# A change to a kernel

A Trainium2 kernel in raw Bass. Each change is traced through the code before it is run; then its result is given, and at the end why.

## The inputs

The reference program's inputs, by name, type and shape:

~~~text
x: float32 [6250, 256]
src: int32 [106250]
dst: int32 [106250]
L0_gnn_W_layer: float32 [256, 256]
L0_gnn_b_layer: float32 [256]
L0_gnn_w_a1: float32 [1, 256]
L0_gnn_b_a1: float32 [1]
L0_gnn_w_a2: float32 [1, 256]
L0_gnn_b_a2: float32 [1]
L0_mix_W_qkv: float32 [256, 768]
L0_mix_b_qkv: float32 [768]
L0_mix_W_out: float32 [256, 256]
L0_mix_b_out: float32 [256]
L0_ffn_router_w: float32 [8, 256]
L0_ffn_w1: float32 [8, 682, 256]
L0_ffn_w2: float32 [8, 256, 682]
L0_ffn_w3: float32 [8, 682, 256]
~~~

## The kernel

This version passes the check below. Parts that the changes do not touch are left out, as marked.

~~~python
from contextlib import ExitStack
import concourse.bass as bass
from concourse import mybir
ALU = mybir.AluOpType
ACT = mybir.ActivationFunctionType
AX = mybir.AxisListType
F32 = mybir.dt.float32
I32 = mybir.dt.int32
BF16 = mybir.dt.bfloat16
P = 128
N = 6250
C = 256
E = 106250
NT = 49
# ... lines 15 to 26 left out
NG = GT // G
# ... lines 28 to 30 left out
XR = 10
TW = C + 2
# ... lines 33 to 35 left out
FC = 6
FL = F - 5 * P
# ... lines 38 to 45 stand in the diff
    assert (E + NBK * 127) // P <= USED <= GT <= SW and 0 < REST <= G and ROWS6 < PAD0 and (2 * N + NE * 127) // P <= MT
    ctx = ExitStack()
    with ctx:
        def sem(name):
            return ctx.enter_context(nc.semaphore(name))
        psum_all = ctx.enter_context(nc.psum_tensor("psum", [P, 8 * 512], F32))
        def dram(name, shape, dt):
            return nc.dram_tensor(name, shape, dt).ap()
        table_d = dram("table", [DUMMY + 1, TW], F32)
# ... lines 55 to 61 stand in the diff
        at = {1: R1, 2: R2, 3: R3, 4: R4}
        ends = {1: R3, 2: R3, 3: R4, 4: 52900}
        def take(region, width, dt=F32, parts=P):
            a = at[region]
            at[region] += width
            assert at[region] <= ends[region], (region, dict(at))
            v = arena[0:parts, a:a + width]
            return v if dt == F32 else v.bitcast(dt)
# ... lines 70 to 72 left out
        ident, ones, before, iota = take(4, P), take(4, P), take(4, P), take(4, P)
        zeros = take(4, 2 * TW)
        iota_i = take(4, P, I32)
        a12 = take(4, 2 * NT)
# ... lines 77 to 89 stand in the diff
        same_b, ohb_b = key_t[:, 0:GT // 2].bitcast(BF16), key_t[:, GT // 2:GT].bitcast(BF16)
        row_f = take(1, SW)
        turn_t = [take(1, SW) for _ in range(2)]
# ... lines 93 to 112 left out
        at[2] = at[1]
        QK, VO, H0, ONE, A0 = 0, 2 * C, 3 * C, 4 * C, 4 * C + 1
        WW, HW = 4 * C + 3, C + 3
# ... lines 116 to 119 left out
        bias = take(2, WW)
        bias_parts = take(2, H0 // 2, BF16)
        ones_b = take(2, P // 2, BF16)
        at_p = at[2]
        psum = [psum_all[:, i * 512:(i + 1) * 512] for i in range(8)]
        s = {}
# ... lines 126 to 139 stand in the diff
            again[new] = (old_, NT)
        again["x2_ready"], again["mid_done"] = ("x2_ready", 0), ("mid_done", 0)
        def after(name, value):
            return value + again[name][1]
        def S(name):
            name = again.get(name, (name, 0))[0]
            if name not in s:
                s[name] = sem(name)
            return s[name]
        def due(value):
            return not isinstance(value, int) or value > 0
# ... lines 151 to 192 left out
        acc = arena[:, R1:R1 + ACC_W]
# ... lines 194 to 197 left out
        at[5], ends[5] = R3 + (NE - LATE) * 4 * F, R4
# ... lines 199 to 215 left out
        at[4] = a1t_at
        restart(2)
        MR = 8
        EARLY_HALVES = 4
        half = [arena[:, R3 - C * (j + 1):R3 - C * j] for j in range(MR)]
        xn2t = [arena[:, R3 - C * MR - C * (j + 1):R3 - C * MR - C * j] for j in range(2)]
        W2_EARLY = min(5, (R3 - C * (MR + 2) - R2) // (FC * C))
        rden = take(4, NT)
        st2 = [take(4, 6) for _ in range(2)]
# ... lines 225 to 252 stand in the diff
        PW = 11 * P
# ... lines 254 to 261 stand in the diff
        def tile_of(t, j):
            return t[j] if isinstance(j, int) else t[bass.ds(j, 1), :, :].rearrange("a p c -> (a p) c")
# ... lines 264 to 295 left out
        def first_sync(sp):
# ... lines 297 to 322 left out
            for i in range(BATCH, XR):
                load_x(i)
            sp.wait_ge(S("zeros_ready"), 1)
# ... lines 326 to 332 stand in the diff
                sp.wait_ge(S("xnt_ready"), i + 1)
                sp.dma_start(xnt_d[i], xnt[i % 3]).then_inc(S(f"xnt_out{i % 3}"), 16)
                if i + XR < NT:
# ... lines 336 to 342 left out
            for j in range(3):
                n = len(range(j, NT, 3))
# ... lines 345 to 351 stand in the diff
            pool.memset(above[:, 0:1], float(SW))
            pool.memset(above[:, NBK:NBK + 1], float(2 * (SW * P - E) - SW * P) / P)
            pool.memset(spread[:, :], 0.0).then_inc(S("iota_ready"), 1)
            pool.iota(lane_i[:, :], pattern=[[P, NT]], base=0, channel_multiplier=1).then_inc(S("pool_lanes"), 1)
            pool.memset(ident[:, :], 0.0)
            pool.memset(before[:, :], 1.0).then_inc(S("pool_set"), 1)
            pool.wait_ge(S("pool_set"), 1)
            pool.affine_select(out=ident[:, :], in_=ident[:, :], compare_op=ALU.not_equal, fill=1.0, base=0,
                               pattern=[[-1, P]], channel_multiplier=1)
            pool.affine_select(out=before[:, :], in_=before[:, :], compare_op=ALU.is_gt, fill=0.0, base=0,
                               pattern=[[1, P]], channel_multiplier=-1).then_inc(S("consts_ready"), 1)
# ... lines 363 to 369 left out
            pool.memset(wc[:, 0, ONE:ONE + 1], 0.0)
# ... lines 371 to 378 stand in the diff
        def first_tensor(pe):
            mm = nc.tensor.matmul
            wo = wout_sb.rearrange("p (k n) -> p k n", k=2)
            def fold():
                pe.wait_ge(S("weights_in"), 16 * 11)
# ... lines 384 to 727 left out
            v.tensor_copy(row_f[:, :], row_t[:, :]).then_inc(S("rows_ready"), 1)
# ... lines 729 to 912 left out
        def mix_tensor(pe):
            mm = nc.tensor.matmul
# ... lines 915 to 960 left out
        def tables_tensor(pe):
            mm = nc.tensor.matmul
# ... lines 963 to 985 left out
        def live(i, lag, n=NG):
            return not isinstance(i, int) or 0 <= i - lag < n
# ... lines 988 to 994 stand in the diff
                    if i == RING - 3:
                        pool.wait_ge(S("kw_done"), 1)
                    if due((i - RING + 1) * G):
                        pool.wait_ge(S("product_done"), (i - RING + 1) * G)
                    for q in range(REST if i == NG - 1 else G):
                        t = i * G + q
                        pool.indirect_dma_start(rows_in[j][:, q * TW:(q + 1) * TW], None, table_d[:, :],
                                                bass.IndirectOffsetOnAxis(ap=col_all[:, t:t + 1], axis=0))\
                            .then_inc(S(f"rows_in{j}"), 16)
            steady(pool, step, 0)
        def gather_tensor(pe):
            mm = nc.tensor.matmul
# ... lines 1007 to 1056 left out
        def gather_scalar(act):
# ... lines 1058 to 1062 left out
            def step(i, j, k):
                if live(i, 0):
# ... lines 1065 to 1067 left out
                    for q in range(G):
                        a(masked[j % 2][:, q * P:(q + 1) * P], hot[j][:, q * P:(q + 1) * P], ACT.Copy,
                          scale=a2s[j % 2][:, q:q + 1]).then_inc(S("masked_ready"), 1)
# ... lines 1071 to 1093 left out
        def gather_vector(dve):
# ... lines 1095 to 1118 left out
            def add(i, j, q, columns):
                if not live(i, 5):
                    return
                t = i - 5
                if t * G + q >= USED:
                    return
                if t == 0 and q == 0:
                    dve.wait_ge(S("acc_cleared"), 1)
                if q == 0:
                    dve.wait_ge(S("alpha_ready"), t + 1)
                dve.wait_ge(S("product_done"), t * G + q + 1)
                if due(t * G + q):
                    dve.wait_ge(S("acc_done"), t * G + q)
                here = acc[:, bass.ds(columns[q], C + 1)]
                v.scalar_tensor_tensor(here, here, alpha[(j - 5) % RING][:, q:q + 1], psum[4 + q][:, 0:C + 1],
                                       ALU.mult, ALU.add).then_inc(S("acc_done"), 1)
            def step(i, j, k):
# ... lines 1136 to 1149 left out
                if live(i, 5):
                    _, columns = nc.values_load_multi_w_load_instructions(
# ... lines 1152 to 1196 left out
                if live(i, 1):
# ... lines 1198 to 1208 left out
                    v.tensor_tensor(dm[:, :], dm0[:, :], same[:, ds(t * G, G)], ALU.mult).then_inc(S("dm_ready"), 1)
            steady(dve, step, 5)
        def pairs(eng, step, lag, n=NT):
            step(0, 0)
            step(1, 1)
            with eng.Fori(1, n // 2) as k:
                step(k * 2, 0)
# ... lines 1216 to 1230 stand in the diff
            def load_mix(m):
                sp.dma_start(mix_in[m % MS][:, 0:2 * C], mix_d[m]).then_inc(S(f"mix_in{m % MS}"), 16)
                sp.dma_start(mix_b[m % MS], x_tiles[m]).then_inc(S(f"mix_in{m % MS}"), 16)
            def load(i):
                j, k = slot_of(i)
                if k > 0:
                    sp.wait_ge(S(f"x2_out{j}"), after(f"x2_out{j}", 16 * k))
                    sp.wait_ge(S("xn2_ready"), i - MR + 1)
                sp.dma_start(half[j], half_d[i]).then_inc(S(f"half_in{j}"), 16)
            def weights(e):
                sp.dma_start(w2_sb[:, e * FC * C:(e + 1) * FC * C], w2[:, e * FC * C:(e + 1) * FC * C]).then_inc(S("w2_in"), 16)
# ... lines 1242 to 1250 left out
                    load_mix(m + MS)
# ... lines 1252 to 1257 stand in the diff
                j, k = slot_of(i)
                sp.wait_ge(S("x2_ready"), after("x2_ready", i + 1))
# ... lines 1260 to 1283 stand in the diff
            def turn(t):
                pe.wait_ge(S("xn2_ready"), t + 1)
                if t > 1:
                    pe.wait_ge(S("xn2t_ready"), after("xn2t_ready", t - 1))
                row = acc[:, t * TW:t * TW + C]
# ... lines 1289 to 1339 stand in the diff
            def step(ins):
                o(ins)
# ... lines 1342 to 1368 stand in the diff
                    step(v.tensor_reduce(best[:, :], H3, AX.X, ALU.max))
# ... lines 1370 to 1417 stand in the diff
                    dve.wait_ge(S(f"half_in{j}"), after(f"half_in{j}", k * 16 + 16))
                    v.scalar_tensor_tensor(half[j], acc[:, i * TW:i * TW + C], rden[:, i:i + 1], half[j], ALU.mult, ALU.add)\
                        .then_inc(S("x2_ready"), 1)
                if 0 <= u < NT:
                    dve.wait_ge(S("std2_ready"), u + 1)
                    v.reciprocal(rstd2[:, u:u + 1], std2[:, u:u + 1]).then_inc(S("rstd2_ready"), 1)
                if i < NT:
# ... lines 1425 to 1427 left out
                    v.bn_stats(st2[i % 2][:, :], half[j]).then_inc(S("st_done"), 1)
                if 0 <= u < NT:
                    dve.wait_ge(S("rstd2_ready"), u + 1)
                    v.scalar_tensor_tensor(shift2[:, u:u + 1], mv2[:, 2 * u:2 * u + 1], -1.0, rstd2[:, u:u + 1], ALU.mult, ALU.mult)\
                        .then_inc(S("norm2_ready"), 1)
# ... lines 1433 to 1498 stand in the diff
                nc.tensor.transpose(psum[7][:, P:C], xs[i % 2][:, P:C], ident[:, :]).then_inc(S("xs_turned"), 1)
            def product(to, i, weights):
# ... lines 1501 to 1543 left out
        def experts_scalar(act):
            a = nc.scalar.activation
            for b in range(2):
                a(gg[b][:, 5 * P:6 * P], zeros[:, 0:P], ACT.Copy).then_inc(S("gg_cleared"), 1)
            act.wait_ge(S("xs_turned"), after("xs_turned", 1))
            a(xst[0][:, :], psum[7][:, 0:C], ACT.Copy).then_inc(S("xst_ready"), 1)
            def weighted(i):
# ... lines 1551 to 1558 stand in the diff
                if i > 1:
                    act.wait_ge(S("silu"), 2 * (i - 1))
                a(sig[i % 2][:, 0:4 * P], gate_ps[:, :], ACT.Sigmoid).then_inc(S("gate_sig"), 1)
                act.wait_ge(S("mid_done"), after("mid_done", i + 1))
# ... lines 1563 to 1574 left out
        def experts_vector(dve):
# ... lines 1576 to 1578 left out
            def pick(i):
# ... lines 1580 to 1583 left out
                to = picked[i % 2].rearrange("p (k n) -> p k n", k=2)
                v.tensor_copy(to[:, :, 0:10 * P].rearrange("p k (m n) -> p k m n", m=2), of[:, :, :, FL:F])
                v.tensor_copy(to[:, :, 10 * P:PW].rearrange("p k (m n) -> p k m n", m=2), of[:, :, :, 0:P // 2])                    .then_inc(S("picked"), 1)
            pick(0)
            for i in range(MT):
                b = i % 2
                if i + 1 < MT:
                    pick(i + 1)
                gate_ps, mid_ps, up_ps = psum[3 * b], psum[3 * b + 1], psum[3 * b + 2]
                dve.wait_ge(S("gate_sig"), i + 1)
                v.tensor_tensor(silu[:, 0:4 * P], gate_ps[:, :], sig[b][:, 0:4 * P], ALU.mult).then_inc(S("silu"), 1)
                dve.wait_ge(S("mid_sig"), i + 1)
                v.tensor_tensor(silu[:, 4 * P:6 * P], mid_ps[:, 0:2 * P], sig[b][:, 4 * P:6 * P], ALU.mult)\
                    .then_inc(S("silu"), 1)
                dve.wait_ge(S("silu"), 2 * i + 2)
                if i > 1:
                    dve.wait_ge(S("y_done"), after("y_done", i - 1))
                v.tensor_tensor(gg[b][:, 4 * P:5 * P], mid_ps[:, 2 * P:3 * P], silu[:, 4 * P:5 * P], ALU.mult)
# ... lines 1602 to 1627 stand in the diff
        def _(sp):
            first_sync(sp)
# ... lines 1630 to 1643 stand in the diff
        @block.vector
        def _(dve):
# ... lines 1646 to 1656 left out
        def _(pe):
# ... lines 1658 to 1667 left out
        def _(act):
# ... lines 1669 to 1712 left out
~~~

## The check

Each version is built for the chip and then run in the instruction-level simulator with its race detector on. The run must end, and the outputs must be finite and agree with the reference within bounds. A version can fail by a data race, a semaphore race, a deadlock, NaN or inf, wrong values, a read of memory that it has not written, or a refusal by the build. The simulator fills memory that was never written with NaN and refuses most reads of bytes that still belong to an earlier tile. The race detector takes semaphore waits and drains, with what follows from them, as order. Queue order serves between TensorE's matmuls and transposes, except in the row-tile case below; on another engine it does not order a compute instruction's write after an earlier compute instruction's read, whatever the distance. It also counts as data races, when nothing orders them, two engines on one PSUM bank and 32-partition quadrant, reads included; two matmuls from different row tiles of one tiling mode into one bank and quadrant; and two Pool instructions in which different Q7 cores both read or both write the same 16 partitions, the cores being counted from each operand's start partition. A wait on an engine's compute instruction covers its earlier compute instructions. Most reads of SBUF or PSUM bytes last written under another tensor's name are refused, padding included.

## Change 1, to the kernel above

~~~diff
--- before.py
+++ after.py
@@ -38,8 +38,9 @@
 NE = 8
 LATE = 2
 MT = 105
-REGION = 50 * P
-RB = 7
+PAIRS = 2 * NT
+LEFT = 40
+HOT_RING = 10
 SLOPE = 0.01
 EPS = 1e-5
 def build(nc, x, src, dst, w_h, w_hT, b_h, w_a, b_a, w_qkv, w_vT, b_qkv, w_out, b_out, b_cols, w_router, w13, w2, out):
@@ -55,7 +56,8 @@
         mix_d = dram("mix_inputs", [NT, P, 2 * C], F32)
         q2t_d, xnt_d = mix_d[:, :, 0:C], mix_d[:, :, C:2 * C]
         half_d = xnt_d
-        xs_d = dram("expert_in", [NE * REGION + P, TW], F32)
+        xn_d = dram("normalised", [NT * P + 1, C], F32)
+        gate_d = dram("gates", [PAIRS * P + 1, 1], F32)
         ACC_W, W2_W, W13_W = NT * TW, NE * FC * C, NE * 2 * 2 * F
         R1, R2, R3, R4 = 0, ACC_W, ACC_W + W2_W, ACC_W + W2_W + W13_W
         arena = ctx.enter_context(nc.sbuf_tensor("arena", [P, 52900], F32))
@@ -77,13 +79,9 @@
         shift = take(4, 1)
         valid = take(4, NT)
         small = take(4, 64)
-        gate = take(4, 2 * NT)
-        pos_i = take(4, 2 * NT, I32)
+        gate = take(4, PAIRS)
         et_i, row_i = take(4, P, I32), take(4, P, I32)
-        zero_i = take(4, NE, I32)
         router = take(4, 2 * NE)
-        token_i = take(4, NT, I32)
-        spare_i, spare = take(4, 1, I32), take(4, 1)
         ohb, prod = arena[:, R1:R1 + GT], arena[:, R1 + GT:R1 + 2 * GT]
         row_t, col_t = take(1, SW, I32), take(1, SW, I32)
         key_t = take(1, SW, I32)
@@ -126,14 +124,22 @@
         again = {}
         for j in range(8):
             again[f"half_in{j}"] = (f"x_in{j}", 80)
-        again["xs_in0"], again["router_in"] = ("x_in8", 80), ("x_in9", 16 * len(range(9, NT, XR)))
+        again["router_in"] = ("x_in9", 16 * len(range(9, NT, XR)))
         for j in range(3):
             n = len(range(j, NT, 3))
             again[f"x2_out{j}"] = (f"h_out{j}", 16 * n)
             again[f"x2_out{j + 3}"] = (f"xnt_out{j}", 16 * n)
         again["x2_out6"], again["x2_out7"] = ("q2t_out0", 16 * len(range(0, NT, 3))), ("q2t_out1", 16 * len(range(1, NT, 3)))
-        again["xs_in1"] = ("q2t_out2", 16 * len(range(2, NT, 3)))
-        again["w2_in"], again["tails_in"] = ("weights_in", 16 * 11), ("edges_in", 96)
+        again["w2_in"] = ("weights_in", 16 * 11)
+        for new, old_ in (("names_ready", "iota_ready"), ("gates_turned", "consts_ready"), ("gates_lifted", "pool_lanes"),
+                          ("counts_added", "folded"), ("experts_turned", "ones_ready"), ("exps_ready", "zeros_ready"),
+                          ("exponents_ready", "spread_ready"), ("counts_ready", "hist_sums"), ("tiles_counted", "first_ready"),
+                          ("gates_ready", "rows_ready"), ("sources_ready", "edges_cleared"), ("places_ready", "pool_filled")):
+            again[new] = (old_, 1)
+        again["gates_out"] = ("edges_in", 96)
+        for new, old_ in (("hot_by_vector", "a12_ready"), ("hot_by_pool", "q2_ready"), ("hot_used", "k2_ready")):
+            again[new] = (old_, NT)
+        again["xn_out"], again["xn_left"] = ("x_in8", 80), ("q2t_out2", 16 * len(range(2, NT, 3)))
         for new, old_ in (("y_done", "h_done"), ("yo_ready", "h_taken"), ("gate_done", "qk_done"),
                           ("xs_turned", "q2_turned"), ("xst_ready", "q2t_ready"), ("up_done", "xn_turned"),
                           ("logits_done", "kn_ready"), ("xn2t_ready", "xnt_ready")):
@@ -225,28 +231,34 @@
         mv2 = take(4, 2 * NT)
         std2, rstd2, shift2 = take(4, NT), take(4, NT), take(4, NT)
         eps2 = take(4, 1)
-        gate2 = take(4, NT)
-        nidx, origin = take(4, NE), take(4, NE)
-        restarts = take(4, NE * 2 * RB)
-        top = take(4, 2 * RB)
-        hit, masked2 = take(4, RB * NE), take(4, RB * NE)
-        best = take(4, RB)
-        below = [take(4, RB * NE + RB) for _ in range(2)]
-        chosen = take(4, NE * 2 * RB)
-        ranks = take(4, NE * 2 * RB)
-        lane_count = take(4, NE)
-        running = [take(4, NE) for _ in range(2)]
+        nidx = take(4, NE)
+        lane_ends, lane_count = take(4, NE + 1), take(4, NE)
         offset = take(4, NE)
-        zsum, den2 = take(4, RB), take(4, RB)
-        pos_f = take(4, 2 * RB)
         etile_i = take(4, NE, I32)
-        etile, eend, estep = take(4, NE), take(4, NE), take(4, NE)
+        etile, eend, estart = take(4, NE), take(4, NE), take(4, NE)
+        passed, et_lane = take(4, NE), take(4, 1)
+        token_i, token = take(4, PAIRS, I32), take(4, PAIRS)
+        spare_i, spare = take(4, 1, I32), take(4, 1)
+        from_i, value_i = take(4, P, I32), take(4, P, I32)
+        slot_gate = [take(4, 1) for _ in range(4)]
         restart(1)
-        xs = [take(1, TW) for _ in range(2)]
-        slot_gate = [take(1, 1) for _ in range(2)]
-        unused = take(1, 1)
-        slot_row = [take(1, 1, I32) for _ in range(2)]
+        xs = [take(1, C) for _ in range(2)]
         xst = [take(1, C) for _ in range(2)]
+        before_experts = at[1]
+        top = take(1, PAIRS)
+        hit, masked2 = take(1, NT * NE), take(1, NT * NE)
+        best = take(1, NT)
+        below = take(1, NT * NE + NT)
+        chosen, ranks = take(1, NE * PAIRS), take(1, NE * PAIRS)
+        pos_f, pos_i = take(1, PAIRS), take(1, PAIRS, I32)
+        place_i, place = take(1, 2 * PAIRS, I32), take(1, 2 * PAIRS)
+        zsum, den2 = take(1, NT), take(1, NT)
+        twice, empty = take(1, MT), take(1, MT)
+        gate_t = take(1, P)
+        lane_hot = [take(1, 2 * P) for _ in range(HOT_RING)]
+        tile_hot = [take(1, 2 * MT) for _ in range(HOT_RING)]
+        assert at[1] <= R1 + LEFT * TW
+        at[1] = before_experts
         sig = [take(1, FC * P) for _ in range(2)]
         silu = take(1, FC * P)
         up_end = [take(1, P) for _ in range(2)]
@@ -254,8 +266,6 @@
         picked = [take(1, 2 * PW) for _ in range(2)]
         gg = [take(1, FC * P) for _ in range(2)]
         yo = [take(1, C) for _ in range(2)]
-        tcmp = psum_all[:, 0:P * NE]
-        ecount = take(4, P)
         w2_sb = arena[:, R2:R3]
         def ds(i, n=1):
             return slice(i, i + n) if isinstance(i, int) else bass.ds(i, n)
@@ -326,7 +336,8 @@
             sp.dma_start(table_d[DUMMY:DUMMY + 1, :], zeros[0:1, 0:TW]).then_inc(S("cleared"), 16)
             sp.dma_start(out[NT * P:, :], zeros[:, 0:C]).then_inc(S("cleared"), 16)
             table_tiles = table_d[0:NT * P, :].rearrange("(t p) c -> t p c", p=P)
-            sp.dma_start(xs_d[NE * REGION:NE * REGION + P, :], zeros[:, 0:TW]).then_inc(S("cleared"), 16)
+            sp.dma_start(xn_d[0:1, :], zeros[0:1, 0:C]).then_inc(S("cleared"), 16)
+            sp.dma_start(gate_d[0:1, :], zeros[0:1, 0:1]).then_inc(S("cleared"), 16)
             for i in range(NT):
                 sp.wait_ge(S("h_taken"), i + 1)
                 sp.dma_start(table_tiles[i], hb[i % 3][:, 0:TW]).then_inc(S(f"h_out{i % 3}"), 16)
@@ -345,7 +356,7 @@
                 sp.wait_ge(S(f"h_out{j}"), 16 * n)
                 sp.wait_ge(S(f"xnt_out{j}"), 16 * n)
                 sp.wait_ge(S(f"q2t_out{j}"), 16 * n)
-            sp.wait_ge(S("cleared"), 16 * 3)
+            sp.wait_ge(S("cleared"), 16 * 4)
         def first_pool(pool):
             pool.iota(iota_i[:, :], pattern=[[1, P]], base=0, channel_multiplier=0)
             pool.iota(lane_ci[:, :], pattern=[[1, 1]], base=0, channel_multiplier=1)
@@ -371,8 +382,6 @@
             pool.memset(wc[:, 1, ONE:ONE + 1], 0.0)
             pool.memset(bias[:, ONE:ONE + 1], 1.0).then_inc(S("pool_filled"), 1)
             pool.iota(tile_i[:, :], pattern=[[1, GT]], base=0, channel_multiplier=0)
-            pool.iota(token_i[:, :], pattern=[[P, NT]], base=1, channel_multiplier=1)
-            pool.iota(spare_i[:, :], pattern=[[P, 1]], base=NT * P + 1, channel_multiplier=1)
             for i in range(NT):
                 pool.wait_ge(S("h_taken"), i + 1)
                 pool.tensor_copy(a12[:, 2 * i:2 * i + 2], hb[i % 3][:, C + 1:C + 3]).then_inc(S("a12_ready"), 1)
@@ -988,7 +997,7 @@
         def gather_pool(pool):
             for j in range(3):
                 pool.wait_ge(S(f"h_out{j}"), 16 * len(range(j, NT, 3)))
-            pool.wait_ge(S("cleared"), 16 * 3)
+            pool.wait_ge(S("cleared"), 16 * 4)
             pool.wait_ge(S("cols_ready"), 1)
             def step(i, j, k):
                 if live(i, 0):
@@ -1216,15 +1225,10 @@
                 step(k * 2 + 1, 1)
             for i in range(n - n % 2, n + lag):
                 step(i, i % 2)
-        NB2 = NT // RB
-        assert NB2 * RB == NT
         NFULL = N // P
         LAST_LANES = N - NFULL * P
         def slot_of(i):
             return i % MR, i // MR
-        def batch_of(i, lag):
-            b, r = divmod(i - lag, RB)
-            return b if r == 0 and 0 <= b < NB2 else None
         def route_sync(sp):
             out_tiles = out[0:NT * P, :].rearrange("(t p) c -> t p c", p=P)
             x_tiles = x.rearrange("(t p) c -> t p c", p=P)
@@ -1252,6 +1256,11 @@
             for i in range(EARLY_HALVES):
                 load(i)
             phase(sp, 2)
+            xn_rows = xn_d[1:NT * P + 1, :].rearrange("(t p) c -> p t c", p=P)
+            acc_tiles = acc.rearrange("p (t c) -> p t c", c=TW)
+            def store_rows(t, n):
+                sp.wait_ge(S("xn2_ready"), t + n)
+                sp.dma_start(xn_rows[:, t:t + n, :], acc_tiles[:, t:t + n, 0:C]).then_inc(S("xn_out" if t < LEFT else "xn_left"), 16)
             for i in range(EARLY_HALVES, MR):
                 load(i)
             for i in range(NT):
@@ -1260,24 +1269,24 @@
                 sp.dma_start(out_tiles[i], half[j]).then_inc(S(f"x2_out{j}"), 16)
                 if i >= 2 and i - 2 + MR < NT:
                     load(i - 2 + MR)
-                q, r = divmod(i, 5)
-                if r == 4 and q < 4:
+                if i % 2 == 1 and i >= 3:
+                    store_rows(i - 3, 2)
+                q, r = divmod(i - LEFT, 2)
+                if r == 0 and 0 <= q < 4:
                     width = LATE * 4 * F // 4
                     part = slice((NE - LATE) * 4 * F + q * width, (NE - LATE) * 4 * F + (q + 1) * width)
                     sp.dma_start(w13_sb[:, part], w13[:, part]).then_inc(S("w13_in"), 16)
-                if r == 4 and 4 <= q < 4 + W2_EARLY:
-                    weights(q - 4)
+            store_rows(NT - 3, 2)
+            store_rows(NT - 1, 1)
+            for e in range(W2_EARLY):
+                weights(e)
             for j in range(MR):
                 sp.wait_ge(S(f"x2_out{j}"), after(f"x2_out{j}", 16 * len(range(j, NT, MR))))
-            sp.wait_ge(S("xn2_ready"), NT)
             sp.wait_ge(S("logits_done"), after("logits_done", NT))
             for e in range(W2_EARLY, NE):
                 weights(e)
-            sp.wait_ge(S("tables2_ready"), 1)
-            for e in range(NE):
-                row = sp.value_load(zero_i[0:1, e:e + 1], min_val=0, max_val=NE * REGION - P)
-                sp.dma_start(xs_d[bass.ds(row, P), :], zeros[:, 0:TW]).then_inc(S("tails_in"), 16)
-            sp.wait_ge(S("tails_in"), after("tails_in", 16 * NE))
+            sp.wait_ge(S("gates_lifted"), after("gates_lifted", 1))
+            sp.dma_start(gate_d[1:PAIRS * P + 1, :].rearrange("(q p) o -> q (p o)", p=P), gate_t[0:PAIRS, :]).then_inc(S("gates_out"), 16)
         def route_tensor(pe):
             mm = nc.tensor.matmul
             pe.wait_ge(S("router_in"), after("router_in", 16))
@@ -1289,51 +1298,53 @@
                 nc.tensor.transpose(psum[2 + t % 2][:, 0:P], row[:, 0:P], ident[:, :])
                 nc.tensor.transpose(psum[2 + t % 2][:, P:C], row[:, P:C], ident[:, :]).then_inc(S("xn2_turned"), 1)
             def route(t):
-                b, r = divmod(t, RB)
                 pe.wait_ge(S("xn2t_ready"), after("xn2t_ready", t + 1))
-                if r == 0 and b > 1:
-                    pe.wait_ge(S("counts_ready"), b - 1)
                 for c in range(2):
-                    last = mm(psum[4 + b % 2][:, r * NE:(r + 1) * NE], xn2t[t % 2][:, c * P:(c + 1) * P],
+                    last = mm(psum[4][:, t * NE:(t + 1) * NE], xn2t[t % 2][:, c * P:(c + 1) * P],
                               router[:, c * NE:(c + 1) * NE], start=(c == 0), stop=(c == 1))
                 last.then_inc(S("logits_done"), 1)
-            def offsets(b):
-                pe.wait_ge(S("counts_ready"), b + 1)
-                if b > 0:
-                    pe.wait_ge(S("slots_ready"), b)
-                    mm(psum[6][:, 0:NE], ones[:, :], running[(b - 1) % 2][:, :], start=True, stop=False)
-                mm(psum[6][:, 0:NE], before[:, :], lane_count[:, :], start=(b == 0), stop=True).then_inc(S("offsets_done"), 1)
-            for i in range(NT + 3):
-                if 0 <= i - 2 < NT:
+            for i in range(1, NT + 2):
+                if i - 1 < NT:
+                    turn(i - 1)
+                if 0 <= i - 2:
                     route(i - 2)
-                if 0 <= i - 1 < NT:
-                    turn(i - 1)
-                b = batch_of(i, RB + 2)
-                if b is not None:
-                    offsets(b)
-            pe.wait_ge(S("running_ready"), NB2)
-            mm(psum[7][:, 0:NE], ones[:, :], running[(NB2 - 1) % 2][:, :], start=True, stop=True).then_inc(S("totals_done"), 1)
+            pe.wait_ge(S("counts_ready"), after("counts_ready", 1))
+            mm(psum[6][:, 0:NE], ones[:, :], lane_count[:, :], start=True, stop=True)
+            mm(psum[6][:, NE:2 * NE], before[:, :], lane_count[:, :], start=True, stop=True).then_inc(S("counts_added"), 1)
+            pe.wait_ge(S("tiles_counted"), after("tiles_counted", 1))
+            nc.tensor.transpose(psum[6][0:1, 2 * NE:2 * NE + P], et_lane[:, 0:1], ident[:, :]).then_inc(S("experts_turned"), 1)
+            for t in range(NT):
+                n = LAST_LANES if t == NFULL else P
+                r = t % HOT_RING
+                pe.wait_ge(S("hot_by_vector"), after("hot_by_vector", t + 1))
+                pe.wait_ge(S("hot_by_pool"), after("hot_by_pool", t + 1))
+                for k in range(2):
+                    last = mm(psum[5][:, 0:MT], lane_hot[r][0:n, k * P:(k + 1) * P], tile_hot[r][0:n, k * MT:(k + 1) * MT],
+                              start=(t == 0 and k == 0), stop=(t == NT - 1 and k == 1))
+                last.then_inc(S("hot_used"), 1)
+            pe.wait_ge(S("gates_ready"), after("gates_ready", 1))
+            nc.tensor.transpose(psum[6][0:PAIRS, C:C + P], gate[:, :], ident[:, :]).then_inc(S("gates_turned"), 1)
         def route_scalar(act):
             a = nc.scalar.activation
             for i in range(NT + 3):
                 if i < NT:
                     act.wait_ge(S("mv_done"), i + 1)
                     a(std2[:, i:i + 1], mv2[:, 2 * i + 1:2 * i + 2], ACT.Sqrt, bias=eps2[:, :]).then_inc(S("std2_ready"), 1)
+                if 0 <= i - 1 < NT:
+                    t = i - 1
+                    act.wait_ge(S("norm2_ready"), t + 1)
+                    a(acc[:, t * TW:t * TW + C], half[t % MR], ACT.Identity, scale=rstd2[:, t:t + 1], bias=shift2[:, t:t + 1])\
+                        .then_inc(S("xn2_ready"), 1)
                 if 0 <= i - 2 < NT:
                     t = i - 2
                     act.wait_ge(S("xn2_turned"), t + 1)
                     if t > 1:
                         act.wait_ge(S("logits_done"), after("logits_done", t - 1))
                     a(xn2t[t % 2][:, :], psum[2 + t % 2][:, 0:C], ACT.Copy).then_inc(S("xn2t_ready"), 1)
-                if 0 <= i - 1 < NT:
-                    t = i - 1
-                    act.wait_ge(S("norm2_ready"), t + 1)
-                    a(acc[:, t * TW:t * TW + C], half[t % MR], ACT.Identity, scale=rstd2[:, t:t + 1], bias=shift2[:, t:t + 1])\
-                        .then_inc(S("xn2_ready"), 1)
-                b = batch_of(i, RB + 2)
-                if b is not None:
-                    act.wait_ge(S("exponents_ready"), b + 1)
-                    a(below[b % 2][:, :], below[b % 2][:, :], ACT.Exp).then_inc(S("exps_ready"), 1)
+            act.wait_ge(S("exponents_ready"), after("exponents_ready", 1))
+            a(below[:, :], below[:, :], ACT.Exp).then_inc(S("exps_ready"), 1)
+            act.wait_ge(S("gates_turned"), after("gates_turned", 1))
+            a(gate_t[0:PAIRS, :], psum[6][0:PAIRS, C:C + P], ACT.Copy).then_inc(S("gates_lifted"), 1)
         def route_vector(dve, o):
             v = nc.vector
             acc3 = acc.rearrange("p (t c) -> p t c", c=TW)
@@ -1342,27 +1353,25 @@
                 dve.wait_ge(S("v_steps"), o.n)
             v.memset(eps2[:, :], EPS)
             v.tensor_scalar(nidx[:, :], iota[:, 0:NE], -1.0, float(NE), ALU.mult, ALU.add)
-            v.tensor_scalar(origin[:, :], iota[:, 0:NE], float(REGION), -1.0, ALU.mult, ALU.add)
-            v.tensor_copy(spare[:, :], spare_i[:, :])
-            o(v.memset(restarts[:, :], 1.0))
+            o(v.memset(lane_ends[:, 0:1], 0.0))
             step(v.tensor_scalar(rden[:, :], acc3[:, :, C], 1e-30, None, ALU.max))
-            v.memset(restarts.rearrange("p (e q) -> p e q", e=NE)[:, :, 0], 0.0)
-            v.tensor_copy(acc3[:, :, C], token_i[:, :])
             step(v.reciprocal(rden[:, :], rden[:, :]))
-            N3 = nidx.unsqueeze(1).to_broadcast([P, RB, NE])
+            N3 = nidx.unsqueeze(1).to_broadcast([P, NT, NE])
             H3 = hit.rearrange("p (t e) -> p t e", e=NE)
             M3 = masked2.rearrange("p (t e) -> p t e", e=NE)
             C4 = chosen.rearrange("p (e k t) -> p e k t", e=NE, k=2)
             C3 = chosen.rearrange("p (e q) -> p e q", e=NE)
             Q3 = ranks.rearrange("p (e q) -> p e q", e=NE)
+            L = psum[4][:, 0:NT * NE]
+            L3 = L.rearrange("p (t e) -> p t e", e=NE)
+            lane_of, tile_of_pair = place[:, 0:PAIRS], place[:, PAIRS:2 * PAIRS]
             def bc(ap):
-                return ap.unsqueeze(2).to_broadcast([P, RB, NE])
-            def choose(b):
-                L = psum[4 + b % 2][:, 0:RB * NE]
-                L3 = L.rearrange("p (t e) -> p t e", e=NE)
-                dve.wait_ge(S("logits_done"), after("logits_done", RB * (b + 1)))
+                return ap.unsqueeze(2).to_broadcast([P, NT, NE])
+            def choose():
+                dve.wait_ge(S("logits_done"), after("logits_done", NT))
+                dve.wait_ge(S("xn_out"), after("xn_out", 16 * (LEFT // 2)))
                 for k, (of, of3) in enumerate(((L, L3), (masked2, M3))):
-                    most = top[:, k * RB:(k + 1) * RB]
+                    most = top[:, k * NT:(k + 1) * NT]
                     step(v.tensor_reduce(most, of3, AX.X, ALU.max))
                     step(v.tensor_tensor(H3, of3, bc(most), ALU.is_equal))
                     step(v.tensor_tensor(H3, H3, N3, ALU.mult))
@@ -1370,48 +1379,62 @@
                     step(v.tensor_tensor(C4[:, :, k, :].rearrange("p e t -> p t e"), N3, bc(best[:, :]), ALU.is_equal))
                     if k == 0:
                         step(v.scalar_tensor_tensor(M3, C4[:, :, 0, :].rearrange("p e t -> p t e"), -3e38, L3, ALU.mult, ALU.add))
-                if b > 1:
-                    dve.wait_ge(S("gates_ready"), b - 1)
-                E = below[b % 2]
-                v.tensor_tensor(E[:, 0:RB * NE].rearrange("p (t e) -> p t e", e=NE), L3, bc(top[:, 0:RB]), ALU.subtract)
-                o(v.tensor_tensor(E[:, RB * NE:RB * NE + RB], top[:, RB:2 * RB], top[:, 0:RB], ALU.subtract))
-                if b == NB2 - 1:
-                    step(v.tensor_tensor(C4[:, :, :, RB - 1], C4[:, :, :, RB - 1],
-                                         valid[:, NT - 1:NT].unsqueeze(1).to_broadcast([P, NE, 2]), ALU.mult))
-                step(v.tensor_tensor_scan(ranks[:, :], restarts[:, :], chosen[:, :], 0.0, ALU.mult, ALU.add))
-                dve.sem_inc(S("exponents_ready"), 1)
-                if b > 0:
-                    dve.wait_ge(S("offsets_done"), b)
-                v.tensor_copy(lane_count[:, :], Q3[:, :, 2 * RB - 1]).then_inc(S("counts_ready"), 1)
-                dve.wait_ge(S("counts_ready"), b + 1)
-                if b == 0:
-                    v.tensor_copy(running[0][:, :], lane_count[:, :]).then_inc(S("running_ready"), 1)
-                else:
-                    v.tensor_tensor(running[b % 2][:, :], running[(b - 1) % 2][:, :], lane_count[:, :], ALU.add)\
-                        .then_inc(S("running_ready"), 1)
-            def place(b):
-                t = slice(b * RB, (b + 1) * RB)
-                E = below[b % 2]
-                dve.wait_ge(S("offsets_done"), b + 1)
-                step(v.tensor_tensor(offset[:, :], psum[6][:, 0:NE], origin[:, :], ALU.add))
-                step(v.tensor_tensor(Q3, Q3, offset.unsqueeze(2).to_broadcast([P, NE, 2 * RB]), ALU.add))
-                dve.wait_ge(S("exps_ready"), b + 1)
-                o(v.tensor_reduce(zsum[:, :], E[:, 0:RB * NE].rearrange("p (t e) -> p t e", e=NE), AX.X, ALU.add))
+                step(v.tensor_tensor(C4[:, :, :, NT - 1], C4[:, :, :, NT - 1],
+                                     valid[:, NT - 1:NT].unsqueeze(1).to_broadcast([P, NE, 2]), ALU.mult))
+            def count():
+                step(v.tensor_tensor_scan(ranks[:, :], chosen[:, :], chosen[:, :], 0.0, ALU.add, ALU.max))
+                step(v.tensor_copy(lane_ends[:, 1:NE + 1], Q3[:, :, PAIRS - 1]))
+                v.tensor_tensor(lane_count[:, :], lane_ends[:, 1:NE + 1], lane_ends[:, 0:NE], ALU.subtract).then_inc(S("counts_ready"), 1)
+                v.tensor_tensor(below[:, 0:NT * NE].rearrange("p (t e) -> p t e", e=NE), L3, bc(top[:, 0:NT]), ALU.subtract)
+                v.tensor_tensor(below[:, NT * NE:NT * NE + NT], top[:, NT:2 * NT], top[:, 0:NT], ALU.subtract)\
+                    .then_inc(S("exponents_ready"), 1)
+                dve.wait_ge(S("counts_added"), after("counts_added", 1))
+                step(v.tensor_scalar(etile_i[:, :], psum[6][:, 0:NE], float(P - 1), None, ALU.add))
+                step(v.tensor_scalar(etile_i[:, :], etile_i[:, :], 7, None, ALU.logical_shift_right))
+                step(v.tensor_copy(etile[:, :], etile_i[:, :]))
+                step(v.tensor_tensor_scan(eend[:, :], ones[:, 0:NE], etile[:, :], 0.0, ALU.mult, ALU.add))
+                step(v.tensor_tensor(estart[:, :], eend[:, :], etile[:, :], ALU.subtract))
+                o(v.tensor_scalar(passed[:, :], eend[:, :], float(NT * P + 1), spare[:, :], ALU.add, ALU.is_le))
+                step(v.scalar_tensor_tensor(offset[:, :], estart[:, :], float(P), psum[6][:, NE:2 * NE], ALU.mult, ALU.add))
+                step(v.scalar_tensor_tensor(offset[:, :], offset[:, :], -1.0, lane_ends[:, 0:NE], ALU.add, ALU.subtract))
+                v.tensor_reduce(et_lane[:, :], passed[:, :], AX.X, ALU.add).then_inc(S("tiles_counted"), 1)
+                step(v.tensor_tensor(Q3, Q3, offset.unsqueeze(2).to_broadcast([P, NE, PAIRS]), ALU.add))
                 step(v.tensor_tensor(Q3, Q3, C3, ALU.mult))
-                o(v.scalar_tensor_tensor(den2[:, :], zsum[:, :], 1e-9, E[:, RB * NE:RB * NE + RB], ALU.mult, ALU.add))
                 step(v.tensor_reduce(pos_f[:, :], ranks.rearrange("p (e q) -> p q e", e=NE), AX.X, ALU.add))
+                step(v.tensor_copy(pos_i[:, :], pos_f[:, :]))
+                o(v.tensor_scalar(place_i[:, 0:PAIRS], pos_i[:, :], P - 1, None, ALU.bitwise_and))
+                step(v.tensor_scalar(place_i[:, PAIRS:2 * PAIRS], pos_i[:, :], 7, None, ALU.logical_shift_right))
+                v.tensor_copy(place[:, :], place_i[:, :]).then_inc(S("places_ready"), 1)
+                dve.wait_ge(S("places_ready"), after("places_ready", 1))
+            def one_hots(t):
+                r = t % HOT_RING
+                if t >= HOT_RING:
+                    dve.wait_ge(S("hot_used"), after("hot_used", t - HOT_RING + 1))
+                for k in range(2):
+                    q = k * NT + t
+                    last = v.tensor_scalar(lane_hot[r][:, k * P:(k + 1) * P], iota[:, :], lane_of[:, q:q + 1], token[:, q:q + 1],
+                                           ALU.is_equal, ALU.mult)
+                    if k == 0:
+                        v.tensor_scalar(tile_hot[r][:, 0:MT], iota[:, 0:MT], tile_of_pair[:, q:q + 1], None, ALU.is_equal)
+                last.then_inc(S("hot_by_vector"), 1)
+            def gates():
+                dve.wait_ge(S("exps_ready"), after("exps_ready", 1))
+                step(v.tensor_reduce(zsum[:, :], below[:, 0:NT * NE].rearrange("p (t e) -> p t e", e=NE), AX.X, ALU.add))
+                second = below[:, NT * NE:NT * NE + NT]
+                step(v.scalar_tensor_tensor(den2[:, :], zsum[:, :], 1e-9, second, ALU.mult, ALU.add))
                 step(v.tensor_scalar(den2[:, :], den2[:, :], 1.0, None, ALU.add))
-                o(v.reciprocal(acc3[:, t, C + 1], den2[:, :]))
-                v.tensor_copy(pos_i.rearrange("p (k t) -> p k t", k=2)[:, :, t], pos_f.rearrange("p (k t) -> p k t", k=2))\
-                    .then_inc(S("slots_ready"), 1)
-                dve.wait_ge(S("v_steps"), o.n)
-                v.tensor_tensor(gate2[:, t], acc3[:, t, C + 1], E[:, RB * NE:RB * NE + RB], ALU.mult).then_inc(S("gates_ready"), 1)
-            def second(b):
-                t = slice(b * RB, (b + 1) * RB)
-                dve.wait_ge(S(f"first_sent{b % 2}"), 16 * RB * (b // 2 + 1))
-                dve.wait_ge(S("gates_ready"), b + 1)
-                v.tensor_copy(acc3[:, t, C + 1], gate2[:, t]).then_inc(S("second_ready"), 1)
-            for i in range(NT + 6):
+                step(v.reciprocal(gate[:, 0:NT], den2[:, :]))
+                v.tensor_tensor(gate[:, NT:2 * NT], gate[:, 0:NT], second, ALU.mult).then_inc(S("gates_ready"), 1)
+            def sources():
+                dve.wait_ge(S("hot_used"), after("hot_used", NT))
+                names = psum[5][:, 0:MT]
+                v.tensor_copy(value_i[:, 0:MT], names)
+                step(v.tensor_scalar(twice[:, :], names, NT * P + 0.5, -float(NT * P), ALU.is_ge, ALU.mult))
+                v.tensor_tensor(from_i[:, 0:MT], names, twice[:, :], ALU.add).then_inc(S("sources_ready"), 1)
+                dve.wait_ge(S("sources_ready"), after("sources_ready", 1))
+                step(v.tensor_scalar(empty[:, :], from_i[:, 0:MT], 0.0, spare[:, :], ALU.is_equal, ALU.mult))
+                step(v.scalar_tensor_tensor(row_i[:, 0:MT], from_i[:, 0:MT], -1.0, empty[:, :], ALU.add, ALU.add))
+            for i in range(NT + 1):
                 u = i - 1
                 if i < NT:
                     j, k = slot_of(i)
@@ -1433,66 +1456,46 @@
                 if i < NT:
                     dve.wait_ge(S("st_done"), i + 1)
                     v.bn_aggr(mv2[:, 2 * i:2 * i + 2], st2[i % 2][:, :]).then_inc(S("mv_done"), 1)
-                b = batch_of(i, RB + 2)
-                if b is not None:
-                    choose(b)
-                b = batch_of(i, RB + 3)
-                if b is not None:
-                    place(b)
-                b = batch_of(i, 2 * RB + 5)
-                if b is not None and b < NB2 - 1:
-                    second(b)
-            dve.wait_ge(S("totals_done"), 1)
-            for e in range(NE):
-                last = v.tensor_scalar(zero_i[:, e:e + 1], psum[7][:, e:e + 1], float(e * REGION), None, ALU.add)
-            o(last)
-            step(v.tensor_scalar(etile_i[:, :], psum[7][:, 0:NE], float(P - 1), None, ALU.add))
-            step(v.tensor_scalar(etile_i[:, :], etile_i[:, :], 7, None, ALU.logical_shift_right))
-            step(v.tensor_copy(etile[:, :], etile_i[:, :]))
-            step(v.tensor_tensor_scan(eend[:, :], ones[:, 0:NE], etile[:, :], 0.0, ALU.mult, ALU.add))
-            step(v.tensor_scalar(estep[:, :], etile[:, :], -float(P), float(REGION), ALU.mult, ALU.add))
-            T3 = tcmp.rearrange("p (t e) -> p t e", e=NE)
-            step(v.tensor_tensor(T3, iota.unsqueeze(2).to_broadcast([P, P, NE]), eend.unsqueeze(1).to_broadcast([P, P, NE]), ALU.is_ge))
-            step(v.tensor_reduce(ecount[:, :], T3, AX.X, ALU.add))
-            step(v.tensor_tensor(T3, T3, estep.unsqueeze(1).to_broadcast([P, P, NE]), ALU.mult))
-            step(v.tensor_scalar(et_i[:, :], ecount[:, :], float(NE - 1), None, ALU.min))
-            step(v.tensor_reduce(ecount[:, :], T3, AX.X, ALU.add))
-            step(v.scalar_tensor_tensor(ecount[:, :], iota[:, :], float(P), ecount[:, :], ALU.mult, ALU.add))
-            step(v.tensor_scalar(row_i[:, :], ecount[:, :], float(NE * REGION), None, ALU.min))
-            dve.sem_inc(S("tables2_ready"), 1)
-            second(NB2 - 1)
-        def dispatch_pool(pool):
-            def send(b, k):
-                for i in range(b * RB, (b + 1) * RB):
-                    n = LAST_LANES if i == NFULL else P
-                    to = bass.IndirectOffsetOnAxis(ap=pos_i[0:n, k * NT + i:k * NT + i + 1], axis=0)
-                    name = f"first_sent{b % 2}" if k == 0 else "second_sent"
-                    pool.indirect_dma_start(xs_d[:, :], to, acc[0:n, i * TW:(i + 1) * TW], None).then_inc(S(name), 16)
-            for b in range(NB2 + 1):
-                if b < NB2:
-                    pool.wait_ge(S("xn2_ready"), RB * (b + 1))
-                    pool.wait_ge(S("slots_ready"), b + 1)
-                    send(b, 0)
-                if b > 0:
-                    pool.wait_ge(S("second_ready"), b)
-                    send(b - 1, 1)
-            for j in range(2):
-                pool.wait_ge(S(f"first_sent{j}"), 16 * RB * len(range(j, NB2, 2)))
-            pool.wait_ge(S("second_sent"), 16 * NT)
-        def experts_sync(sp):
-            def step(i, b):
-                if live(i, 0, MT):
-                    if due(i - 1):
-                        sp.wait_ge(S("fields_taken"), i - 1)
-                    row = sp.value_load(row_i[0:1, i:i + 1], min_val=0, max_val=NE * REGION)
-                    sp.dma_start(xs[b][:, :], xs_d[bass.ds(row, P), :]).then_inc(S(f"xs_in{b}"), 16)
-            for i in range(MT):
-                step(i, i % 2)
+                if i == 10:
+                    dve.wait_ge(S("names_ready"), after("names_ready", 1))
+                    v.tensor_copy(spare[:, :], spare_i[:, :])
+                    o(v.tensor_copy(token[:, :], token_i[:, :]))
+            choose()
+            count()
+            for t in range(NT):
+                if t == 3:
+                    dve.wait_ge(S("experts_turned"), after("experts_turned", 1))
+                    o(v.tensor_scalar(et_i[0:1, :], psum[6][0:1, 2 * NE:2 * NE + P], float(NE - 1), None, ALU.min))
+                one_hots(t)
+            gates()
+            sources()
+        def route_pool(pool):
+            pool.iota(token_i[:, :], pattern=[[P, PAIRS]], base=1, channel_multiplier=1)
+            pool.iota(spare_i[:, :], pattern=[[P, 1]], base=NT * P + 1, channel_multiplier=1).then_inc(S("names_ready"), 1)
+            pool.wait_ge(S("places_ready"), after("places_ready", 1))
+            for t in range(NT):
+                r = t % HOT_RING
+                if t >= HOT_RING:
+                    pool.wait_ge(S("hot_used"), after("hot_used", t - HOT_RING + 1))
+                nc.gpsimd.tensor_scalar(tile_hot[r][:, MT:2 * MT], iota[:, 0:MT], place[:, PAIRS + NT + t:PAIRS + NT + t + 1], None,
+                                        ALU.is_equal).then_inc(S("hot_by_pool"), 1)
+            pool.wait_ge(S("xn_out"), after("xn_out", 16 * (LEFT // 2)))
+            pool.wait_ge(S("xn_left"), after("xn_left", 16 * len(range(LEFT, NT, 2))))
+            pool.wait_ge(S("sources_ready"), after("sources_ready", 1))
+            expert_rows(pool, 0)
+        def expert_rows(pool, i):
+            if i > 1:
+                pool.wait_ge(S("xs_turned"), after("xs_turned", i - 1))
+            pool.indirect_dma_start(xs[i % 2][:, :], None, xn_d[:, :], bass.IndirectOffsetOnAxis(ap=from_i[:, i:i + 1], axis=0))\
+                .then_inc(S(f"xs_in{i % 2}"), 16)
+        def expert_gates(pool, i):
+            pool.indirect_dma_start(slot_gate[i % 4][:, :], None, gate_d[:, :], bass.IndirectOffsetOnAxis(ap=value_i[:, i:i + 1], axis=0))\
+                .then_inc(S(f"gate_in{i % 4}"), 16)
         def experts_tensor(pe):
             mm = nc.tensor.matmul
             pe.wait_ge(S("w2_in"), after("w2_in", 16 * NE))
             def turn(i):
-                pe.wait_ge(S(f"xs_in{i % 2}"), after(f"xs_in{i % 2}", i // 2 * 16 + 16))
+                pe.wait_ge(S(f"xs_in{i % 2}"), i // 2 * 16 + 16)
                 if i > 0:
                     pe.wait_ge(S("xst_ready"), after("xst_ready", i))
                 nc.tensor.transpose(psum[7][:, 0:P], xs[i % 2][:, 0:P], ident[:, :])
@@ -1551,8 +1554,8 @@
                 act.wait_ge(S("y_done"), after("y_done", i + 1))
                 if i > 1:
                     act.wait_ge(S(f"added{i % 2}"), i // 2 * 16)
-                act.wait_ge(S("fields_taken"), i + 1)
-                a(yo[i % 2][:, :], psum[6][:, 0:C], ACT.Copy, scale=slot_gate[i % 2][:, :]).then_inc(S("yo_ready"), 1)
+                act.wait_ge(S(f"gate_in{i % 4}"), i // 4 * 16 + 16)
+                a(yo[i % 2][:, :], psum[6][:, 0:C], ACT.Copy, scale=slot_gate[i % 4][:, :]).then_inc(S("yo_ready"), 1)
             for i in range(MT):
                 gate_ps, mid_ps = psum[3 * (i % 2)], psum[3 * (i % 2) + 1]
                 act.wait_ge(S("gate_done"), after("gate_done", i + 1))
@@ -1602,26 +1605,25 @@
                 v.tensor_tensor(gg[b][0:FL, 5 * P:6 * P], up_end[b][0:FL, :], silu[0:FL, 5 * P:6 * P], ALU.mult)
                 dve.wait_ge(S("up_done"), after("up_done", i + 1))
                 v.tensor_tensor(gg[b][:, 0:4 * P], up_ps[:, :], silu[:, 0:4 * P], ALU.mult).then_inc(S("gg_ready"), 1)
-                dve.wait_ge(S(f"xs_in{b}"), after(f"xs_in{b}", i // 2 * 16 + 16))
-                v.tensor_scalar(unused[:, :], xs[b][:, C:C + 1], 0.0, spare[:, :], ALU.is_equal, ALU.mult)\
-                    .then_inc(S("unused_ready"), 1)
-                dve.wait_ge(S("unused_ready"), i + 1)
-                if i > 1:
-                    dve.wait_ge(S("yo_ready"), after("yo_ready", i - 1))
-                    dve.wait_ge(S(f"added{b}"), i // 2 * 16)
-                v.tensor_copy(slot_gate[b][:, :], xs[b][:, C + 1:C + 2])
-                v.scalar_tensor_tensor(slot_row[b][:, :], unused[:, :], -1.0, xs[b][:, C:C + 1], ALU.add, ALU.add)\
-                    .then_inc(S("fields_taken"), 1)
         def experts_pool(pool):
-            def step(i, b):
-                pool.wait_ge(S("fields_taken"), i + 1)
+            pool.wait_ge(S("gates_out"), after("gates_out", 16))
+            expert_gates(pool, 0)
+            expert_rows(pool, 1)
+            expert_gates(pool, 1)
+            def add(i):
                 pool.wait_ge(S("yo_ready"), after("yo_ready", i + 1))
-                if due(i):
-                    pool.wait_ge(S(f"added{1 - b}"), (i + b) * 8)
-                pool.sem_inc(S("pool_steps"), 1)
-                pool.indirect_dma_start(out[:, :], bass.IndirectOffsetOnAxis(ap=slot_row[b][:, 0:1], axis=0), yo[b][:, :], None,
-                                        compute_op=ALU.add).then_inc(S(f"added{b}"), 16)
-            pairs(pool, step, 0, MT)
+                if i > 0:
+                    pool.wait_ge(S(f"added{(i - 1) % 2}"), (i - 1) // 2 * 16 + 16)
+                pool.indirect_dma_start(out[:, :], bass.IndirectOffsetOnAxis(ap=row_i[:, i:i + 1], axis=0), yo[i % 2][:, :], None,
+                                        compute_op=ALU.add).then_inc(S(f"added{i % 2}"), 16)
+            for i in range(MT):
+                if i + 2 < MT:
+                    expert_rows(pool, i + 2)
+                if i > 0:
+                    add(i - 1)
+                if i + 2 < MT:
+                    expert_gates(pool, i + 2)
+            add(MT - 1)
             for b in range(2):
                 pool.wait_ge(S(f"added{b}"), 16 * len(range(b, MT, 2)))
         @block.sync
@@ -1630,14 +1632,13 @@
             phase(sp, 1)
             route_sync(sp)
             phase(sp, 3)
-            experts_sync(sp)
         @block.gpsimd
         def _(pool):
             first_pool(pool)
             pool.drain().then_inc(S("stage_done"), 1)
             gather_pool(pool)
             phase(pool, 2)
-            dispatch_pool(pool)
+            route_pool(pool)
             pool.sem_inc(S("stage_done"), 1)
             pool.wait_ge(S("stage_done"), 15)
             experts_pool(pool)
~~~

### Trace

1. The diff, in order.
- Constants: `REGION`, `RB` go; `PAIRS`=98, `LEFT`=40, `HOT_RING`=10 arrive.
- DRAM: `xs_d` is replaced by `xn_d` [6273, 256] and `gate_d` [12545, 1].
- Region 4: `pos_i`, `zero_i`, `token_i` and `spare` leave the first layout.
- `again`: new names over old semaphores, bases 1, 49, 80, 96, 256.
- Second layouts: batch buffers leave region 4. Region 1 gets `xs`, `xst`, then routing temporaries, then `at[1] = before_experts` lays expert buffers over the temporaries.
- `first_sync`, `first_pool`, `gather_pool`: two zero rows, `cleared` 48 to 64, two iotas moved.
- `route_sync`: `store_rows`, w13 and w2 timing, gate store; tails removed.
- `route_tensor`/`scalar`/`vector`: unbatched routing with logits in bank 4, names in bank 5, counts and turned gates in bank 6.
- `route_pool` replaces `dispatch_pool`; `experts_sync` goes; the expert pool gathers rows and gates.

2. Are the row-store counts right? `store_rows(i - 3, 2)` runs for odd i from 3 to 47, so t=0,2,...,44; then t=46 with 2 tiles and t=48 with 1. Below 40 there are 20 stores, and the waits ask `16 * (LEFT // 2)`=320. From 40 there are 40, 42, 44, 46, 48: five, matching `len(range(40, 49, 2))`. `x_in8` had loads 8, 18, 28, 38, 48 = 80, the base. `cleared` has four DMAs, 64. These counts close.

3. Can the routing loops deadlock? Sync at i=3 has `x2_ready` 4 and asks `xn2_ready` 2. Scalar tile 1 needs `norm2_ready` 2, produced in vector trip 2, which precedes x2 of trip 3. PE runs turn(0); turn(1), route(0); ...; turn(48), route(47); route(48). Scalar trip i writes xn2 of i-1, then waits for turn(i-2), whose row was written one trip earlier. The last trip needs `logits_done` 47 for t=48, from route(46). No cycle.

4. PSUM. Bank 4 receives 49 groups of 8 columns, each closed before the next starts; a later start clears bits, not data, so 392 finished sums stay. Bank 5 has one group, started at t=0, k=0 and read after `hot_used` 49. Bank 6: vector reads of columns 0:16 are finished by `step` before `tiles_counted`, after which PE writes columns 16:144; `et_i` is read at t=3, before `gates_ready` lets PE write 256:384. Scalar alone reads that. No two engines meet in a bank.

5. Arithmetic. The scan `max(state + c, c)` on 0/1 values is a running sum over expert-major pairs; the offset `estart*128 + before - 1 - lane_ends` turns it into a slot. Tokens are 128q+p+1, at most 12544; pairs from 49 on exceed 6272.5 and lose 6272, giving the `xn_d` row, while the full value is the `gate_d` row. An empty slot gives 0, the zero row, and output row 6272+p. `passed` compares eend+6273 with 6273+p. This closes as correct values.

6. Operands. Pool's `tensor_scalar` reads `iota` and `place`, both SBUF. Vector instructions take at most one PSUM tensor (`L3` with `bc(top)`, or `names` with `twice`). The two pointer scalars `lane_of` and `token` are both fp32. Legal.

7. One-hot ring. Vector and Pool write disjoint halves of `tile_hot[r]`, both after `hot_used` reaches t-9; PE waits for both before reading. At t=10, slot 0, each waits for 1 use. Closed.

8. Region 1 offsets: `xs` 0:512, `xst` 512:1024; `top` 1024:1122, `hit` to 1514, `masked2` to 1906, `best` to 1955, `below` to 2396, `chosen` to 3180, `ranks` to 3964, `pos_f` to 4062, `pos_i` to 4160, `place_i` to 4356, `place` to 4552, `zsum` to 4601, `den2` to 4650, `twice` to 4755, `empty` to 4860, `gate_t` 4860:4988, the rings to 9648. The limit is 40*258=10320. These overlay acc tiles 0 to 37; `choose` waits for `logits_done` 49 (PE reads) and `xn_out` (DMA reads). Closed. `xs[0]`, gathered before phase 3, lies on tile 0, covered by `xn_out` and by `sources_ready`.

9. Expert buffers start at 1024 again: `sig` to 2560, `silu` to 3328, `up_end` to 3584, `picked[0]` 3584:6400, `picked[1]` to 9216, `gg` to 10752, `yo` to 11264. The last two reach acc tiles 40 to 43, which DMAs read; Pool waits `xn_left` before its `stage_done` increment, so that overlay is ordered.

10. Is the same true of `gate_t`, inside `picked[0]`? Its reader is the last DMA of `route_sync`: `sp.dma_start(gate_d[1:PAIRS * P + 1, :]..., gate_t[0:PAIRS, :]).then_inc(S("gates_out"), 16)`. Nothing waits for it there; the removed block ended with `sp.wait_ge(S("tails_in"), ...)`. The only `gates_out` wait printed is at the head of `experts_pool`, after Pool has passed `stage_done` 15.

11. Who writes 4860:4988 next? `pick(0)` opens the vector's expert stage. With PW=1408, the k=0 half of `picked[0]` is 3584:4992; the first copy covers 3584:4864 and the second 4864:4992. Together they overwrite all of `gate_t`, on partitions 0 to 97 among others.

12. Does anything order the DMA's read before that write? `phase(sp, 3)` is left out. `first_sync` waits explicitly for all its stores before `phase(sp, 1)`, which suggests the phase does not. The Trainium skill's DMA page says the order an author has is the completion semaphore, and its PSUM page that a drain waits for the engine to go idle; neither makes a queue's drain cover its DMAs. Unchanged lines in `pick` cannot ask for `edges_in` at 112, as the increment is new. Pool's wait orders only Pool, and `pick(0)` needs nothing from Pool after 15.

13. Remaining places. `expert_rows(i)` waits for turn(i-2); `expert_gates(i+2)` comes after `yo_ready` i, and four slots suffice; adds are chained through `added`. `gate_d` is read only after `gates_out`. These close.

14. Weighing: counts, values, banks and rings hold. The one open access is the vector write of `picked[0]` over `gate_t` while the gate store may still be reading it; it sits on every run, since no printed edge joins them and the store is issued last before the phase change. A data race is the forecast; the remaining doubt is the unseen body of `phase`.

Verdict before the run: it fails with a data race (chance of passing: 17 in 100).

### Result

The version failed with a data race.

~~~text
RaceCondition: Single-core race (core 0)
WRITE(arena) without proper synchronization with prior op READ(arena) that updates edges_in to 112, but this WRITE only waited on edges_in >= 96. The prior op is SDMA packets on HWDGE queue of SP (qSPDynamicHW) engines 0,1,2,3,4,5,6,7,8,9,10,11,12,13 (#506 on engine 0).
Prior Instruction I-1024 :  SP DMACopy wait:S[pool_lanes]>=2 out=[dt.float32@gates_set+1:[[128, 98], [1, 128]]] in=[dt.float32@arena_set+4860:[[52900, 98], [1, 128]]] queue=qSPDynamicHW mode=Copy oob_is_err=True cce_op=AluOpType.bypass single_packet=False ant_dge_precooked=True  update:S[edges_in]+=16
Current Instruction I-23488 : DVE TensorCopy out=[dt.float32@arena_set+3584:[[52900, 128], [1408, 2], [1, 1280]]] in=[dt.float32@arena_set:R[DVE_tmp_23495][[52900, 128], [682, 4], [1, 640]]] 
~~~

## Trying a fix

Steps 10 to 12 found this: I-1024 is the `gate_t` store at 4860, raising `edges_in` to 112; I-23488 is `pick(0)` at 3584, ordered only past 96. A sync wait before `phase(sp, 3)` closes the read for every engine; Pool's later wait cannot.

~~~diff
--- before.py
+++ after.py
@@ -1288,4 +1288,5 @@
             sp.wait_ge(S("gates_lifted"), after("gates_lifted", 1))
             sp.dma_start(gate_d[1:PAIRS * P + 1, :].rearrange("(q p) o -> q (p o)", p=P), gate_t[0:PAIRS, :]).then_inc(S("gates_out"), 16)
+            sp.wait_ge(S("gates_out"), after("gates_out", 16))
         def route_tensor(pe):
             mm = nc.tensor.matmul
~~~

The sync engine now passes `phase(sp, 3)` only after `edges_in` reaches 112, so the vector's stage wait, likely for `stage_done` 15 as on Pool, puts `pick(0)` after the read. The store needs only `gates_lifted`, which precedes the phase, so no cycle arises, and no count or space changes. The remaining risk is a later fault in the expert stage that this race hid, such as one in the gathers or in the values. Chance of passing: 85 in 100.

The patched version failed with a data race.

~~~text
RaceCondition: Single-core race (core 0)
WRITE(arena) without proper synchronization with prior op READ(arena) which is DVE instruction #5005, but this WRITE is only synchronized with DVE instructions through #5002.
Prior Instruction I-23538 : DVE TensorTensor wait:S[xn_turned]>=50 out=[dt.float32@arena_set+9216:[[52900, 128], [1, 512]]] in=[dt.float32@psum_set+1024:[[4096, 128], [1, 512]], dt.float32@arena_set+2560:[[52900, 128], [1, 512]]] op=AluOpType.mult  update:S[gg_ready]++1
Current Instruction I-23566 : DVE TensorTensor wait:S[gate_sig]>=2 out=[dt.float32@arena_set+2560:[[52900, 128], [1, 512]]] in=[dt.float32@psum_set+1536:[[4096, 128], [1, 512]], dt.float32@arena_set+1792:[[52900, 128], [1, 512]]] op=AluOpType.mult  update:S[silu]++1
~~~

### A second try, on top of the first

The `gate_t` race is gone; a second one that it hid shows. I-23538 is the last product of trip 0 in `experts_vector`: it writes `gg[0]` at 9216 and reads `silu[:, 0:4 * P]` at 2560. I-23566 is the first `silu` write of trip 1, at 2560 again. Both are vector instructions, and queue order does not put a write after an earlier read. Change 1 removed the block that ended each trip, whose `dve.wait_ge(S("unused_ready"), i + 1)` followed a later instruction and so covered that read. The repair here is a wait on the reader itself, which raises `gg_ready` once per trip: i before trip i. Placed ahead of the first `silu` write, it covers the second half, columns `4 * P:6 * P`, as well.

~~~diff
--- before.py
+++ after.py
@@ -1596,4 +1596,6 @@
                 gate_ps, mid_ps, up_ps = psum[3 * b], psum[3 * b + 1], psum[3 * b + 2]
                 dve.wait_ge(S("gate_sig"), i + 1)
+                if i > 0:
+                    dve.wait_ge(S("gg_ready"), i)
                 v.tensor_tensor(silu[:, 0:4 * P], gate_ps[:, :], sig[b][:, 0:4 * P], ALU.mult).then_inc(S("silu"), 1)
                 dve.wait_ge(S("mid_sig"), i + 1)
~~~

At trip i the vector engine has already issued i increments of `gg_ready`, so the wait always ends, and the next increment is ordered after it. All reads of `silu` in the previous trip come no later than the counted product. The message prints `gg_ready` under its own name, so no base is owed. What remains is a hidden order that the removed `unused_ready` or `fields_taken` waits also gave, or a wrong value after the last trip. Chance of passing: 84 in 100.

The patched version passed the check.

The runs confirm both waits together: the first, run alone, removed the `gate_t` race, and the second ended the `silu` race; the patched version was not run on a chip. Both order the write after the read. For `silu` this is shown for the check only: both instructions stand in one vector queue, and no harm on a chip is shown. "closes the read for every engine" rested on the left-out body of `phase`; the run bears it out for Vector only. The first gives up overlap of the gate store with the phase change; waiting before `pick(0)` was another place.

## Why change 1 failed

The Trainium skill's DMA page supplies the first rule: a DMA's data is known to have moved only when its full semaphore count has arrived. Before the change, `route_sync` ended by waiting for its last DMAs, under `tails_in`.

The check's statement supplies the second: outside TensorE, queue order does not put a compute instruction's write after an earlier compute instruction's read. The removed `unused_ready` wait had given that order.

By the `gate_t` race a chip could be harmed too. Vector and DMA run independently, so an overwritten column could send a wrong gate to `gate_d`. That harm is not run.

The trace in hindsight. The forecast was right, and steps 10 to 12 decided it.

Steps 3 and 4 each hold a false wording, and step 12 gives a reason that does not follow. Step 3, "The last trip needs `logits_done` 47": the scalar loop ends at i=51, which does nothing; t=48 is served at i=50. Step 4, "`et_i` is read at t=3": `et_i` is written there, from columns 16:144 of bank 6. Step 12, "cannot ask for `edges_in` at 112, as the increment is new": the removed tails already raised that semaphore from 96 to 224, so a new increment alone does not rule out an older wait at 112.

Step 12 also rested on the left-out bodies of `phase` and `pick`; the first message settles that doubt, showing that only 96 was awaited.

Step 13 did not look at the reuse of `silu` from trip to trip, so step 14's "The one open access" is wrong. The first message could not show this, since the `gate_t` race came earlier; the run of the first try did, and the patched version restores the order.

To carry over. When a change lays temporaries under buffers of a later phase, find every DMA that reads or writes each temporary and check that the first overwrite of those bytes is ordered after that DMA's access, for example by a wait for its full count on the overwriting engine or by another engine's wait that the overwrite is itself ordered after, as with the sync wait here. When it removes a wait, check which earlier reads and writes that wait had also covered, and that each is still ordered where its bytes are reused.
